# A change to a kernel

A Trainium2 kernel in Tile for eight cores. Each change is traced through the code before it is run; then its result is given, and at the end why.

## The reference

~~~python
import numpy as np
import jax
import jax.numpy as jnp
def _softmax(x, axis=-1):
    return jax.nn.softmax(x, axis=axis)
def _gelu(x):
    return jax.nn.gelu(x, approximate=True)
def _silu(x):
    return jax.nn.silu(x)
def _sigmoid(x):
    return jax.nn.sigmoid(x)
def _layernorm(x, axis=-1, eps=1e-05):
    m = jnp.mean(x, axis=axis, keepdims=True)
    v = jnp.var(x, axis=axis, keepdims=True)
    return (x - m) / jnp.sqrt(v + eps)
def _scatter_add(tgt, idx, src, axis=0):
    return tgt.at[idx].add(src)
def _segment_sum(src, seg, n):
    return jax.ops.segment_sum(src, seg, n)
kernel_name = 'mk_cond_resid_d1_seqx_r4_a0b8fd'
def setup_float32(seed: int=0):
    np.random.seed(seed)
    _w = jnp.asarray
    def _rec_inputs():
        import jax
        import jax.numpy as jnp
        _rk = jax.random.key(0)
        x = -0.000125 + 0.9999 * jax.random.normal(jax.random.fold_in(_rk, 1), (32, 256, 256), jnp.float32)
        _lenS = 256 - jax.random.randint(jax.random.fold_in(_rk, 7), (32,), 0, max(1, 256 // 4) + 1, jnp.int32)
        _lenS2 = 256 - jax.random.randint(jax.random.fold_in(_rk, 8), (32,), 0, max(1, 256 // 4) + 1, jnp.int32)
        cond_1024 = -0.00493535 + 1.00056 * jax.random.normal(jax.random.fold_in(_rk, 11), (32, 256), jnp.float32)
        return (x, cond_1024)
    x, cond_1024 = _rec_inputs()
    def _L0_cond_setup():
        import jax, jax.numpy as jnp
        import numpy as np
        import math
        N, T, D, H = (64, 128, 256, 256)
        key = jax.random.key(0)
        k1, k2, k3, k4 = jax.random.split(key, 4)
        x = jax.random.normal(k1, (N, T, D), dtype=jnp.float32)
        h0 = jax.random.normal(k2, (N, H), dtype=jnp.float32)
        Wx = jax.random.normal(k3, (D, 4 * H), dtype=jnp.float32) / math.sqrt(D)
        Wh = jax.random.normal(k4, (H, 4 * H), dtype=jnp.float32) / math.sqrt(H)
        b = jnp.zeros((4 * H,), dtype=jnp.float32)
        return {'x': x, 'h0': h0, 'Wx': Wx, 'Wh': Wh, 'b': b}
    _L0_cond_all = _L0_cond_setup()
    _L0_cond_in = {k: v for k, v in _L0_cond_all.items() if k in ('Wx', 'Wh', 'b')}
    del _L0_cond_all
    return {'x': x, 'cond_1024': cond_1024, 'L0_cond_Wx': _L0_cond_in['Wx'], 'L0_cond_Wh': _L0_cond_in['Wh'], 'L0_cond_b': _L0_cond_in['b']}
def reference_float32(x, cond_1024, L0_cond_Wx, L0_cond_Wh, L0_cond_b):
    import jax
    import jax.numpy as jnp
    def _L0_cond_ref(x, h0, Wx, Wh, b):
        import jax, jax.numpy as jnp
        import numpy as np
        import math
        N, T, D, H = (64, 128, 256, 256)
        Hdim = h0.shape[1]
        xW = jnp.einsum('ntd,dg->ntg', x, Wx) + b
        def step(carry, xw_t):
            prev_h, prev_c = carry
            a = xw_t + prev_h @ Wh
            i = jax.nn.sigmoid(a[:, :Hdim])
            f = jax.nn.sigmoid(a[:, Hdim:2 * Hdim])
            o = jax.nn.sigmoid(a[:, 2 * Hdim:3 * Hdim])
            g = jnp.tanh(a[:, 3 * Hdim:])
            next_c = f * prev_c + i * g
            next_h = o * jnp.tanh(next_c)
            return ((next_h, next_c), next_h)
        c0 = jnp.zeros_like(h0)
        _, hs = jax.lax.scan(step, (h0, c0), jnp.swapaxes(xW, 0, 1))
        return jnp.swapaxes(hs, 0, 1)
    x = x + _L0_cond_ref(x, cond_1024, L0_cond_Wx, L0_cond_Wh, L0_cond_b)
    return x
_drawn_inputs = setup_float32
def setup_float32(seed=0):
    import zlib
    import numpy as np
    out = dict(_drawn_inputs(seed))
    spreads = {'L0_cond_b': (0.0, 0.1)}
    factors = {'cond_1024': 4.679}
    for name, (base, spread) in spreads.items():
        noise = np.random.default_rng([zlib.crc32(name.encode()), seed]).standard_normal(out[name].shape)
        drawn = base * np.exp(spread * noise) if base else spread * noise
        out[name] = jnp.asarray(drawn.astype(out[name].dtype))
    for name, factor in factors.items():
        out[name] = (out[name] * factor).astype(out[name].dtype)
    return out
def setup_inputs():
    return {k: jnp.asarray(v).astype(jnp.bfloat16) for k, v in setup_float32(0).items()}
def reference(**inputs):
    out = reference_float32(**{k: v.astype(jnp.float32) for k, v in inputs.items()})
    return jax.tree.map(lambda v: v.astype(jnp.bfloat16), out)
~~~

## The kernel

This version passes the check below.

~~~python
from concourse import mybir
import concourse.bass as bass
from concourse.masks import make_identity
BF = mybir.dt.bfloat16
F32 = mybir.dt.float32
ACT = mybir.ActivationFunctionType
ALU = mybir.AluOpType
ENG = mybir.EngineType
S, L, W = 16, 16, 24
K = W + L
R = 4
NP = L // 2
DIRECT = 2
def input_shard_spec():
    return {
        "x": (("core_a", "core_b", "hbm"), None, None),
        "cond_1024": (("core_a", "core_b", "hbm"), None),
    }
def jof(kk):
    return (kk - W) % L
def sof(kk):
    return max(0, -((kk - W) // L))
CH = {"i": 0, "f": 2, "o": 4, "g": 6}
def kernel(tc, ins, outs):
    nc = tc.nc
    x, cond = ins["x"], ins["cond_1024"]
    wx_d, wh_d, b_d = ins["L0_cond_Wx"], ins["L0_cond_Wh"], ins["L0_cond_b"]
    out = outs[0]
    mm = nc.tensor.matmul
    act = nc.scalar.activation
    tt = nc.vector.tensor_tensor
    with (
        tc.sbuf_pool(name="const", bufs=1) as const,
        tc.sbuf_pool(name="work", bufs=2) as work,
        tc.psum_pool(name="psum", bufs=1) as psum,
    ):
        xsb = const.tile([128, 8, 256], BF, name="xsb")
        wx = const.tile([128, 2, 1024], BF, name="wx")
        wh = const.tile([128, 2, 1024], BF, name="wh")
        bia = const.tile([128, 128], BF, name="bia")
        nc.vector.memset(bia[:], 0.0)
        h0 = const.tile([R, 256], BF, name="h0")
        xo = const.tile([128, NP, 256], BF, name="xo")
        xin = x[:, :, :].flatten().rearrange("(p j d) -> p j d", p=128, j=8)
        nc.sync.dma_start(out=xsb[:, 0:3], in_=xin[:, 0:3])
        nc.sync.dma_start(out=bia[0:8], in_=b_d[:].rearrange("(m p) -> m p", p=128))
        nc.sync.dma_start(out=wx[:], in_=wx_d[:, :].rearrange("(k p) g -> p k g", p=128))
        nc.sync.dma_start(out=h0[:], in_=cond[:, :])
        nc.sync.dma_start(out=wh[:], in_=wh_d[:, :].rearrange("(k p) g -> p k g", p=128))
        nc.sync.dma_start(out=xsb[:, 3:8], in_=xin[:, 3:8])
        xv = x[:, :, :].flatten().rearrange("(q n t d) -> t q n d", q=R * S, t=2, d=256)
        for par in range(2):
            nc.sync.dma_start(out=xo[64 * par:64 * par + 64], in_=xv[par])
        zz = const.tile([128, 128], BF, name="zz")
        nc.vector.memset(zz[:], 0.0)
        warm = const.tile([128, 1], F32, name="warm")
        act(warm[:], zz[:, 0:1], ACT.Sigmoid)
        idt = const.tile([128, 128], BF, name="idt")
        make_identity(nc, idt[:])
        sel = const.tile([128, 8, 64], BF, name="sel")
        nc.gpsimd.memset(sel[:], 0.0)
        nc.gpsimd.affine_select(
            out=sel[:], in_=sel[:], compare_op=ALU.not_equal, fill=1.0, base=0,
            pattern=[[-1, 8], [0, 64]], channel_multiplier=1,
        )
        hA = const.tile([128, 2, 2, 2, S], BF, name="hA")
        hT = [hA[:, :, g] for g in range(2)]
        cc = [const.tile([128, 2, 2, S], F32, name=f"cc{g}") for g in range(2)]
        xT = const.tile([128, 8, 2, 2, R, S], BF, name="xT")
        xw = [const.tile([128, 8, R, S], BF, name=f"xw{j}") for j in range(L)]
        bbc = const.tile([128, 8, R * S], F32, name="bbc")
        osb = [const.tile([128, 256], BF, name=f"osb{p}") for p in range(NP)]
        every = [const.tile([128, 8, 256], BF, name=f"every{p}") for p in range(NP)]
        for g in range(2):
            nc.vector.memset(hT[g][:], 0.0)
            nc.vector.memset(cc[g][:], 0.0)
        bank = {n: psum.tile([128, 512], F32, name=f"b{n}") for n in "figo"}
        pb = [psum.tile([128, 512], F32, name=f"bp{b}") for b in range(2)]
        ob = [psum.tile([128, 512], F32, name=f"bo{b}") for b in range(2)]
        def gv(g, n):
            return bank[n][:, 64 * g:64 * g + 64].rearrange("p (m r s) -> p m r s", m=2, r=2)
        px = [b[:, 0:256].rearrange("p (m q) -> p m q", m=4) for b in pb]
        def prep_mm(kk, b):
            j = jof(kk)
            for m in range(4 * b, 4 * b + 4):
                for k in range(2):
                    mm(px[b][:, m % 4, :], wx[:, k, m * 128:(m + 1) * 128], xT[:, j % 8, k, j // 8].rearrange("p r s -> p (r s)"), start=(k == 0), stop=(k == 1))
        def prep_ev(kk, b):
            dst = xw[jof(kk)][:, 4 * b:4 * b + 4].rearrange("p m r s -> p m (r s)")
            bb = bbc[:, 4 * b:4 * b + 4]
            if b == 0:
                t = work.tile([128, 4, R * S], F32, name="pe0")
                nc.scalar.copy(t[:], px[0])
                nc.gpsimd.tensor_tensor(out=dst, in0=t[:], in1=bb, op=ALU.add)
            else:
                tt(out=dst, in0=px[1], in1=bb, op=ALU.add)
        def transp(jp, pt):
            for k in range(2):
                mm(pt[:, k * 128:(k + 1) * 128], xsb[:, jp, k * 128:(k + 1) * 128], idt[:], start=True, stop=True)
        def transp_ev(jp, pt, eng):
            src = pt.rearrange("p (k q h) -> p k h q", k=2, h=2)
            dst = xT[:, jp].rearrange("p k h r s -> p k h (r s)")
            if eng == "v":
                nc.vector.tensor_copy(dst, src)
            else:
                nc.scalar.copy(dst, src)
        def dummy(n, dst):
            mm(dst[:, 0:n], zz[:], zz[:, 0:n], start=True, stop=True)
        def inj(g, kk, names):
            if kk >= K:
                return
            sg = sof(kk)
            j = jof(kk)
            for n in names:
                c = CH[n]
                dst = gv(g, n)[:, :, :, sg:S]
                if kk < DIRECT:
                    mm(dst, bia[:], sel[:, c:c + 2, 0:2 * (S - sg)], start=True, stop=False)
                    for m in range(2):
                        for k in range(2):
                            mm(gv(g, n)[:, m, :, sg:S], wx[:, k, (c + m) * 128:(c + m + 1) * 128], xT[:, j % 8, k, j // 8, 2 * g:2 * g + 2, 0:S - sg], start=False, stop=(kk == 0 and m == 1 and k == 1))
                else:
                    mm(dst, idt[:], xw[j][:, c:c + 2, 2 * g:2 * g + 2, 0:S - sg], start=True, stop=False)
        def hmm(g, kk, n):
            if kk == 0:
                return
            a = slice(sof(kk), S)
            for m in range(2):
                for k in range(2):
                    c0 = (CH[n] + m) * 128
                    mm(gv(g, n)[:, m, :, a], wh[:, k, c0:c0 + 128], hT[g][:, k, :, a], start=False, stop=(k == 1 and m == 1))
        tmp = [dict(), dict()]
        def gate(g, kk, n):
            a = slice(sof(kk), S)
            t = tmp[g][n] = work.tile([128, 2, 2, S], BF if n == "o" else F32, name=f"s{n}{g}")
            act(t[:, :, :, a], gv(g, n)[:, :, :, a], ACT.Tanh if n == "g" else ACT.Sigmoid)
        def tanhc(g, kk):
            a = slice(sof(kk), S)
            t = tmp[g]["t"] = work.tile([128, 2, 2, S], BF, name=f"th{g}")
            act(t[:, :, :, a], cc[g][:, :, :, a], ACT.Tanh)
        def fc(g, kk):
            a = slice(sof(kk), S)
            t = tmp[g]["fc"] = work.tile([128, 2, 2, S], F32, name=f"fc{g}")
            tt(out=t[:, :, :, a], in0=tmp[g]["f"][:, :, :, a], in1=cc[g][:, :, :, a], op=ALU.mult)
        def ig(g, kk):
            a = slice(sof(kk), S)
            t = tmp[g]["ig"] = work.tile([128, 2, 2, S], F32, name=f"ig{g}")
            tt(out=t[:, :, :, a], in0=tmp[g]["i"][:, :, :, a], in1=tmp[g]["g"][:, :, :, a], op=ALU.mult)
        def cadd(g, kk):
            a = slice(sof(kk), S)
            tt(out=cc[g][:, :, :, a], in0=tmp[g]["fc"][:, :, :, a], in1=tmp[g]["ig"][:, :, :, a], op=ALU.add)
        def hout(g, kk):
            a = slice(sof(kk), S)
            tt(out=hT[g][:, :, :, a], in0=tmp[g]["o"][:, :, :, a], in1=tmp[g]["t"][:, :, :, a], op=ALU.mult)
        def out_x(kk):
            q = 64 * (jof(kk) % 2)
            mm(ob[jof(kk) // 2 % 2][q:q + 64, 0:256], idt[:, q:q + 64], xo[:, jof(kk) // 2], start=True, stop=False, tile_position=(0, q))
        def out_mm(kk):
            q = 64 * (jof(kk) % 2)
            for k in range(2):
                mm(ob[jof(kk) // 2 % 2][q:q + 64, k * 128:(k + 1) * 128], hA[:, k].rearrange("p g r s -> p (g r s)"), idt[:], start=False, stop=(k == 1), tile_position=(0, q))
        def out_ev(kk):
            p = jof(kk) // 2
            nc.scalar.copy(osb[p][:], ob[p % 2][:, 0:256])
        with (
            tc.collective(replica_groups=[list(range(8))], shared_outs=[e[:] for e in every], sems=NP) as col,
            tc.manual_schedule(engines={ENG.PE, ENG.Activation, ENG.DVE}),
        ):
            ov = out[:, :, :].flatten().rearrange("(R q j d) -> j q R d", R=8, q=R * S, j=L)
            def send(kk):
                p = jof(kk) // 2
                n = col.remote_dma_broadcast_einops(every[p][:], osb[p][:], remote_sem=col.sems[p], repeat="R p f -> S p R f")
                col.wait_inc(col.sems[p], n, acquire=[every[p][:]])
                for par in range(2):
                    nc.sync.dma_start(out=ov[2 * p + par], in_=every[p][64 * par:64 * par + 64])
            for i in range(20):
                dummy(128, bank["f"])
            for jp, e in enumerate("vaa"):
                transp(jp, bank["iog"[jp]][:, 0:256])
                transp_ev(jp, bank["iog"[jp]][:, 0:256], e)
            for b in range(2):
                mm(px[b], bia[:], sel[:, 4 * b:4 * b + 4], start=True, stop=True)
            hp = ob[1][:, 0:2 * R].rearrange("p (k r) -> p k r", k=2)
            for k in range(2):
                mm(hp[:, k], h0[:, k * 128:(k + 1) * 128], idt[:R, :R], start=True, stop=True)
            for b in range(2):
                nc.vector.tensor_copy(bbc[:, 4 * b:4 * b + 4], px[b])
            for s in range((W - 1) // L + 1):
                nc.vector.tensor_copy(hA[:, :, :, :, s], hp.rearrange("p k (g r) -> p k g r", g=2))
            for i in range(4):
                dummy(128, bank["f"])
            def gates(g, kk):
                inj(g, kk, "f")
                inj(g, kk, "i")
                hmm(g, kk, "f")
                gate(g, kk, "f")
                inj(g, kk, "g")
                hmm(g, kk, "i")
                gate(g, kk, "i")
                hmm(g, kk, "g")
                gate(g, kk, "g")
                inj(g, kk, "o")
                hmm(g, kk, "o")
            for kk in range(K):
                pk = kk + 2 if DIRECT <= kk + 2 < L + DIRECT else None
                ek = kk + 1 if DIRECT <= kk + 1 < L + DIRECT else None
                ok = kk - 1 if kk - 1 >= W else None
                tj = kk + 3 if kk + 3 < 8 else None
                gates(0, kk)
                if kk > 0:
                    hout(1, kk - 1)
                fc(0, kk)
                ig(0, kk)
                cadd(0, kk)
                gate(0, kk, "o")
                if pk is not None:
                    prep_mm(pk, 0)
                if ok is not None:
                    out_x(ok)
                    out_mm(ok)
                elif pk is None:
                    dummy(128, ob[0])
                    dummy(128, ob[0])
                if ek is not None:
                    prep_ev(ek, 1)
                gates(1, kk)
                tanhc(0, kk)
                fc(1, kk)
                hout(0, kk)
                ig(1, kk)
                cadd(1, kk)
                gate(1, kk, "o")
                if tj is not None:
                    transp(tj, ob[0][:, 0:256])
                if pk is not None:
                    prep_ev(pk, 0)
                    prep_mm(pk, 1)
                if tj is not None:
                    transp_ev(tj, ob[0][:, 0:256], "a")
                if ok is not None and jof(ok) % 2 == 1:
                    out_ev(ok)
                    send(ok)
                tanhc(1, kk)
            hout(1, K - 1)
            out_x(K - 1)
            out_mm(K - 1)
            out_ev(K - 1)
            send(K - 1)
~~~

## The check

Each version is built for the chip and then run in the instruction-level simulator with its race detector on. The run must end, and the outputs must be finite and agree with the reference within bounds. A version can fail by a data race, a semaphore race, a deadlock, NaN or inf, wrong values, a read of memory that it has not written, or a refusal by the build. The simulator fills memory that was never written with NaN and refuses most reads of bytes that still belong to an earlier tile. Tile gives a tile its slot at its first write; tiles of one tag take their slots in the order in which the code first writes them, while other ready work may be reordered; a deadlock over slots is found when the kernel is built.

## Change 1, to the kernel above

~~~diff
--- before.py
+++ after.py
@@ -51,7 +51,7 @@
         xv = x[:, :, :].flatten().rearrange("(q n t d) -> t q n d", q=R * S, t=2, d=256)
         for par in range(2):
             nc.sync.dma_start(out=xo[64 * par:64 * par + 64], in_=xv[par])
-        zz = const.tile([128, 128], BF, name="zz")
+        zz = const.tile([128, 256], BF, name="zz")
         nc.vector.memset(zz[:], 0.0)
         warm = const.tile([128, 1], F32, name="warm")
         act(warm[:], zz[:, 0:1], ACT.Sigmoid)
@@ -105,7 +105,7 @@
             else:
                 nc.scalar.copy(dst, src)
         def dummy(n, dst):
-            mm(dst[:, 0:n], zz[:], zz[:, 0:n], start=True, stop=True)
+            mm(dst[:, 0:n], zz[:, 0:128], zz[:, 0:n], start=True, stop=True)
         def inj(g, kk, names):
             if kk >= K:
                 return
@@ -208,35 +208,34 @@
                 tj = kk + 3 if kk + 3 < 8 else None
                 gates(0, kk)
                 if kk > 0:
+                    if ek is not None and ek > DIRECT:
+                        prep_ev(ek, 1)
                     hout(1, kk - 1)
                 fc(0, kk)
                 ig(0, kk)
                 cadd(0, kk)
                 gate(0, kk, "o")
+                if tj is not None:
+                    transp(tj, ob[0][:, 0:256])
+                    transp_ev(tj, ob[0][:, 0:256], "a")
+                gates(1, kk)
+                fc(1, kk)
+                ig(1, kk)
+                tanhc(0, kk)
+                hout(0, kk)
+                gate(1, kk, "o")
                 if pk is not None:
                     prep_mm(pk, 0)
+                    prep_ev(pk, 0)
+                    prep_mm(pk, 1)
+                if pk == DIRECT:
+                    prep_ev(pk, 1)
                 if ok is not None:
                     out_x(ok)
                     out_mm(ok)
                 elif pk is None:
-                    dummy(128, ob[0])
-                    dummy(128, ob[0])
-                if ek is not None:
-                    prep_ev(ek, 1)
-                gates(1, kk)
-                tanhc(0, kk)
-                fc(1, kk)
-                hout(0, kk)
-                ig(1, kk)
+                    dummy(256, ob[0])
                 cadd(1, kk)
-                gate(1, kk, "o")
-                if tj is not None:
-                    transp(tj, ob[0][:, 0:256])
-                if pk is not None:
-                    prep_ev(pk, 0)
-                    prep_mm(pk, 1)
-                if tj is not None:
-                    transp_ev(tj, ob[0][:, 0:256], "a")
                 if ok is not None and jof(ok) % 2 == 1:
                     out_ev(ok)
                     send(ok)
~~~

### Trace

1. The diff, in order.
 - `zz` grows from [128, 128] to [128, 256] bf16, 256 more bytes per partition, and its memset covers all of it.
 - `dummy` takes `zz[:, 0:128]` as the stationary operand and `zz[:, 0:n]` as the moving one.
 - `prep_ev(ek, 1)` moves to before `hout(1, kk - 1)`, for `ek > DIRECT` only (`px[1]`, `xw`).
 - `transp` and `transp_ev` move to before `gates(1, kk)` (`ob[0]`, `xT`).
 - `fc(1)`, `ig(1)`, `tanhc(0)`, `hout(0)` and `gate(1, "o")` now come before the prep and output matmuls (`hA`, `cc`, `tmp`).
 - `prep_mm(pk, 0)`, `prep_ev(pk, 0)` and `prep_mm(pk, 1)` sit together, with `prep_ev(pk, 1)` added for `pk == DIRECT`.
 - `out_x(ok)` and `out_mm(ok)` move below them (`ob`, `hA`). One `dummy(256, ob[0])` replaces two of 128.
 - `cadd(1, kk)` moves below these.

2. `zz` and `dummy`. For n=128 the moving slice is 128 columns; for n=256 it is all 256, which the memset wrote. The output of 256 fp32 is 1 KiB, inside one 2 KiB bank. The stationary operand is 128 columns. All are legal; `warm` still reads column 0. Closed.

3. Does every `xw[j]` half 1 get written before `inj` reads it? At kk=0, pk=2: `prep_mm(2, 1)` is followed at once by `prep_ev(2, 1)`, with jof(2)=(2-24)%16=10. At kk=1, ek=2 fails `ek > DIRECT`, so nothing repeats; pk=3 fills `px[1]`. At kk=2, ek=3 evacuates it after `gates(0, 2)`, and `inj(0, 3)` comes at kk=3. At kk=15, pk=17 is the last; at kk=16, ek=17 is still below L+DIRECT=18 and evacuates into j=9, read at kk=17. At kk=17, ek is None. Sixteen values, kk=2 to 17, cover all sixteen j, and later trips reuse them. Half 0 is evacuated in the trip that makes it. The `px[1]` read at kk precedes the next `prep_mm(pk, 1)` of that trip. Closed by these counts.

4. Is `xT` ready for `prep_mm`? Rows 0, 1, 2 come before the loop. At trip kk, `transp(kk+3)` writes row kk+3 and `prep_mm` reads row (kk+2)%8: kk=0 reads 2, kk=1 reads 3 made at kk=0, kk=5 reads 7 made at kk=4. From kk=6 the row wraps to 0. Every read has an earlier writer. The `xsb` rows come from DMAs that precede the loop. Closed.

5. `ob[0]` users. `transp` runs at kk=0 to 4, and `dummy` at kk=16 to 24, where pk is None and ok is None. `out_x(24)` first writes at kk=25 with start=True on partitions 0 to 63, and `out_x(25)` on 64 to 127. The PSUM page of the Trainium skill states that a first matmul clears bits over the bank only in the quadrants it writes, so the second half's start does not clear the first half's bits. `transp_ev` on ScalarE follows its `transp`, and the next writer follows it in the traced order, so Tile's dependency tracking separates them. Closed.

6. Can the fixed order on PE, Activation and DVE deadlock? Each reader stands after its writer in the traced order: `tanhc(0)` after `cadd(0)`, `hout(0)` after `tanhc(0)` and `gate(0, "o")`, `cadd(1)` after `fc(1)` and `ig(1)`, `tanhc(1)` after `cadd(1)`. Waits over `work` slots also point backwards: each tag such as `th0` or `sf1` is taken once a trip with two slots, and its last reader, for example `hout(1, kk - 1)` of `so1`, comes before the slot is needed again two trips on. `pe0` is read by the gpsimd add, which waits on nothing later. No cycle appears.

7. `hA` and `out_mm`. `out_mm(ok)` with ok=kk-1 reads `hA[:, k].rearrange("p g r s -> p (g r s)")`: both groups, all 64 columns. Which step does each group hold at that point? `hT = [hA[:, :, g] for g in range(2)]`, and `hout(g, kk)` overwrites `hT[g]` in place; there is a single `hA` in `const` with bufs=1.
 - Old order in trip kk: `hout(1, kk - 1)`, then `out_mm(kk-1)`, then `hout(0, kk)`. At the read, group 0 holds step kk-1 (from the previous trip) and group 1 holds kk-1. Consistent.
 - New order: `hout(1, kk - 1)`, `gates(1, kk)`, `fc(1, kk)`, `ig(1, kk)`, `tanhc(0, kk)`, `hout(0, kk)`, `gate(1, kk, "o")`, then `out_x(ok)` and `out_mm(ok)`.

8. By hand at kk=25, ok=24, jof(24)=0: `hout(0, 25)` has written `hT[0]` with `a = slice(sof(25), S)`; sof(25)=max(0, -(1//16))=0, so all 16 segments are replaced. `out_mm(24)` then multiplies group 0 = h of step 25 and group 1 = h of step 24 onto `xo[:, 0]`, partitions 0 to 63. Tile records the read as following that write, so the dependency enforces the new value. Group 0 rows of j=0 get the state meant for j=1.

9. Middle and last trips: at kk=32, ok=31, j=7, group 0 holds step 32, meant for j=8. At kk=39, ok=38, j=14, group 0 holds step 39, meant for j=15. Only `out_mm(K - 1)` after the loop reads a consistent pair, since no `hout(0, 40)` follows. So 15 of 16 time positions are wrong in half of the rows. Does any later line rewrite those outputs? `out_ev` copies `ob` to `osb`, and `send` broadcasts it to `every` and writes it to `out` once; nothing corrects it.

10. Recurrence itself: `gates(0, kk+1)` reads `hT[0]` after `hout(0, kk)`, and `gates(1, kk)` reads `hT[1]` after `hout(1, kk - 1)`. The states remain right and finite; only the output pairing is off. The size of the error is the difference between neighbouring LSTM states, which with random inputs of unit spread is of the order of h itself, a few tenths beside x of order 1.

11. Weighing. The build, slots, banks and semaphores show no fault, and no unwritten byte is read. The one fault is certain on every schedule: `out_mm(kk-1)` follows `hout(0, kk)`, so group 0's outputs are one time step late in content. The values stay finite, so the forecast is a mismatch with the reference.

Verdict before the run: it gives wrong values (chance of passing: 3 in 100).

### Result

The version gave wrong values.

~~~text
AssertionError: relative error 1.412046e-01 > 2e-2
assert 0.14120455445892585 < 0.02
~~~

## Trying a fix

Step 7 found this fault: the relative error 1.412046e-01, against the bound 2e-2, comes from `out_mm(ok)` standing below `hout(0, kk)`. The repair must read `hA` between `hout(1, kk - 1)` and `hout(0, kk)`; only the output pair has to move.

~~~diff
--- before.py
+++ after.py
@@ -223,4 +223,7 @@
                 ig(1, kk)
                 tanhc(0, kk)
+                if ok is not None:
+                    out_x(ok)
+                    out_mm(ok)
                 hout(0, kk)
                 gate(1, kk, "o")
@@ -231,8 +234,5 @@
                 if pk == DIRECT:
                     prep_ev(pk, 1)
-                if ok is not None:
-                    out_x(ok)
-                    out_mm(ok)
-                elif pk is None:
+                if ok is None and pk is None:
                     dummy(256, ob[0])
                 cadd(1, kk)
~~~

At each `out_mm(ok)` both groups of `hA` now hold step kk-1, and `hout(0, kk)` waits for that read. PE reaches the output matmuls after `gates(1, kk)`, whose inputs need nothing later, so no cycle forms. The dummy condition still selects kk=16 to 24. Space is unchanged. The small risk is a second numerical fault in the moved prep work, but the counts of `px` and `xw` uses speak against it. Chance of passing: 93 in 100.

The patched version passed the check.

The pass confirms that the place of `out_x(ok)` and `out_mm(ok)` was the fault and that it hid no second one that this check sees; the patched version was not run on a chip. The patch cures the fault and keeps the rest of the change. It gives up the late place of the output matmuls, so `hout(0, kk)` again waits for `out_mm(ok)`. Anywhere between `hout(1, kk - 1)` and `hout(0, kk)` would serve, for example straight after `gates(1, kk)`. The forecast's "must read" holds only while `hA` is a single buffer updated in place; keeping the states of two steps in separate buffers would lift it.

## Why change 1 failed

Tile orders dependent accesses as they are traced, so a read placed after an in-place write gets the newer value, and no race appears. Before the change, `hout(1, kk - 1)` stood above the output matmuls and `hout(0, kk)` below them, and only this placing kept the groups in step. A chip running change 1 would compute the same wrong outputs (not run).

The trace in hindsight. The forecast was right, and for the real cause. Step 7 decided it by setting the old and new place of `out_mm` against `hout(0, kk)`; steps 8 and 9 counted the damage, and 15 of 16 positions in half the rows recounts correctly.

Step 10 has a false phrase, "random inputs of unit spread": `cond_1024` is multiplied by 4.679 and `L0_cond_b` has spread 0.1. Its conclusion stands, since an error of 0.14 is compatible with state differences of a few tenths in half of the rows beside x of order 1.

The counts in steps 3, 4 and 5 recount correctly. The failing run reached the comparison with the reference, and the patched version passed with the same slots and the same order of the other lines, so the simulator bears out steps 2 to 6. No second fault showed.

To carry over. When a matmul that reads a state buffer is moved in a software-pipelined loop, list every in-place writer of each part of that buffer between the old and new position, and check that each part still holds the step that the read is meant for.
